# A change to a kernel

A Trainium2 kernel in raw Bass. Each change is traced through the code before it is run; then its result is given, and at the end why.

## The inputs

From the reference program:

~~~python
kernel_name = 'mk_seq_postln_d2_jaxref_r8_fa46b1'
~~~

The reference program's inputs, by name, type and shape:

~~~text
L0_attn_x: float32 [2, 2048, 256]
L0_attn_W_in: float32 [256, 1216]
L0_attn_W_out: float32 [512, 256]
L0_attn_dt_bias: float32 [64]
L0_attn_A_log: float32 [64]
L0_attn_D_param: float32 [64]
L0_attn_B_bias: float32 [64, 64]
L0_attn_C_bias: float32 [64, 64]
L0_attn_rope_freqs: float32 [64, 32]
L0_attn_norm_w: float32 [512]
L0_ffn_gate_w: float32 [256, 8]
L0_ffn_w1: float32 [8, 256, 224]
L0_ffn_w2: float32 [8, 224, 256]
L0_ffn_w3: float32 [8, 256, 224]
L0_ffn_sw1: float32 [256, 224]
L0_ffn_sw2: float32 [224, 256]
L0_ffn_sw3: float32 [256, 224]
L0_ffn_expert_bias: float32 [8]
L1_attn_ln_w: float32 [256]
L1_attn_ln_b: float32 [256]
L1_attn_W_in: float32 [256, 768]
L1_attn_b_in: float32 [768]
L1_attn_W_out: float32 [256, 256]
L1_attn_b_out: float32 [256]
L1_ffn_gate_w: int32 [1024, 256]
L1_ffn_gate_scale: float32 [1024]
L1_ffn_up_w: int32 [1024, 256]
L1_ffn_up_scale: float32 [1024]
L1_ffn_down_w: int32 [256, 1024]
L1_ffn_down_scale: float32 [256]
~~~

## The kernel

This version passes the check below. Parts that the changes do not touch are left out, as marked.

~~~python
import math
from contextlib import ExitStack
import concourse.bass as bass
from concourse import mybir
F32 = mybir.dt.float32
F32R = mybir.dt.float32r
BF16 = mybir.dt.bfloat16
ALU = mybir.AluOpType
ACT = mybir.ActivationFunctionType
BATCH, SEQ, DM = 2, 2048, 256
TOK = BATCH * SEQ
P = 128
KT = DM // P
L = 128
NC = SEQ // L
CT = BATCH * L
NH, HD, NS = 64, 8, 64
DI = NH * HD
NB = 4
HB = NH // NB
NG = HB // 2
NQ = HB // 4
QA = NH // 4
MAGIC = 12582912.0
# ... lines 25 to 27 left out
def at_least(e, sem, t, per, n, beside=None):
    v = t * per + n
    if isinstance(v, int) and v <= 0:
        return
    if beside is not None:
        e.wait_ge(beside, 1)
    e.wait_ge(sem, v)
def spread(ap, n):
    return bass.AP(tensor=ap.tensor, offset=ap.offset, ap=[list(z) for z in ap.ap] + [[0, n]])
def repeat(ap, n):
    pairs = [list(z) for z in ap.ap]
    return bass.AP(tensor=ap.tensor, offset=ap.offset, ap=[pairs[0], [0, n]] + pairs[1:])
def skew(ap, by):
    pairs = [list(z) for z in ap.ap]
    pairs[-2][0] += by
    return bass.AP(tensor=ap.tensor, offset=ap.offset, ap=pairs)
def on_all_partitions(ap):
    return bass.AP(tensor=ap.tensor, offset=ap.offset, ap=[[0, P]] + [list(z) for z in ap.ap])
def two_step_loop(e, body, steps, first=2, last=0):
    for t in range(first):
        body(t, t % 2)
    with e.Fori(first // 2, (steps - last) // 2) as j:
        body(j * 2, 0)
        body(j * 2 + 1, 1)
    for t in range(steps - last, steps):
        body(t, t % 2)
def project_and_decay(nc, held, I, W):
    with ExitStack() as ctx:
        def sb(name, shape, dt=F32):
            return ctx.enter_context(nc.sbuf_tensor("p0_" + name, shape, dt))
        def ps(name, n=512):
            return ctx.enter_context(nc.psum_tensor("p0_" + name, [P, n], F32))
# ... lines 60 to 62 left out
        S = {n: signal(nc, held, "p0_" + n) for n in names}
# ... lines 64 to 69 left out
        bias = sb("bias", [P, NH])
# ... lines 71 to 90 left out
        phi = sb("phi", [NH, CT])
# ... lines 92 to 96 left out
        pieces = sb("pieces", [NH, 2, 3, CT], BF16)
        negs = sb("negs", [NH, 2, 3, CT], BF16)
# ... lines 99 to 106 left out
        wu = sb("wu", [P, 2, BATCH, DI])
# ... lines 108 to 110 left out
        ph_ps = ps("ph_ps")
# ... lines 112 to 116 left out
        def _(e):
# ... lines 118 to 132 left out
            def store(t, p):
# ... lines 134 to 161 left out
            def step(t, p, more=True):
                store(t, p)
                if more:
                    load(t + 2, p)
# ... lines 166 to 181 left out
            def step(t, p):
                if not (isinstance(t, int) and t < 2):
                    at_least(e, stored[p], (t - p) , 8 * NST, 0)
                at_least(e, S["piece_ok"], t, 3, 3)
                e.tensor_tensor(negs[:, p, :, :], repeat(none[:, :], 3), pieces[:, p, :, :], ALU.subtract).then_inc(S["neg_ok"], 1)
                at_least(e, S["u_ok"], t, 2, 2)
                at_least(e, S["w_ok"], t, 1, 1)
                for b in range(BATCH):
                    e.tensor_tensor(wu[:, p, b, :].rearrange("p (h d) -> p h d", d=HD),
                                    u[:, p, b, :].rearrange("p (h d) -> p h d", d=HD),
                                    spread(w[:, b, :], HD), ALU.mult).then_inc(S["wu_ok"], 1)
# ... lines 193 to 271 left out
        def _(e):
            e.wait_ge(S["prep"], 7)
            e.tensor_scalar(nA_bc[:, :], nA_bc[:, :], -1.0, None, ALU.mult).then_inc(S["prep"], 1)
            e.tensor_scalar(nA_hm[:, :], nA_hm[:, :], -1.0, None, ALU.mult).then_inc(S["prep"], 1)
            e.wait_ge(S["prep"], 9)
            def step(t, p):
# ... lines 278 to 318 left out
                e.tensor_tensor(f1[:, :], phi[:, :], pp[:, p, 0, :], ALU.subtract).then_inc(S["f_ok"], 1)
# ... lines 320 to 327 left out
                for n in range(2):
                    e.tensor_tensor(expo[:, n, :, :], cum_ps[:, n * 2 * NH:(n + 1) * 2 * NH].rearrange("p (b h) -> p b h", b=BATCH),
                                    repeat(nA_bc[:, :], BATCH), ALU.mult).then_inc(S["sufA_ok"], 1)
                for b in range(BATCH):
                    at_least(e, S["xs_mm"], t, 2, b + 1)
                    at_least(e, S["dt_ok"], t, 1, 1)
                    e.tensor_tensor(u[:, p, b, :].rearrange("p (h d) -> p h d", d=HD),
                                    xs_ps[b][:, :].rearrange("p (h d) -> p h d", d=HD),
                                    spread(dt[:, b, :], HD), ALU.mult).then_inc(S["u_ok"], 1)
# ... lines 337 to 341 left out
            two_step_loop(e, step, NC)
def state_space_scan(nc, held, I, W):
    T = NB * NC
    with ExitStack() as ctx:
        def sb(name, shape, dt=F32):
# ... lines 347 to 359 stand in the diff
        mask4 = sb("mask4", [P, 4, P], BF16)
        ind = sb("ind", [15, 4])
        turn = sb("turn", [P, 1])
# ... lines 363 to 375 stand in the diff
        wu = sb("wu", [P, 2, BATCH, HB * HD])
        dec = sb("dec", [P, 2, NG * BATCH])
        et = sb("et", [P, 2, CT])
        uexp = sb("uexp", [P, 2, BATCH, HB, 32])
        mg = sb("mg", [P, 2, 512])
        rn = sb("rn", [P, 2, 4, 512])
        ab = sb("ab", [P, 4, 512])
        sn = sb("sn", [P, 2, NG, CT])
        cs = sb("cs", [P, 2, NG, CT])
        pc = sb("pc", [P, 2, 2, CT])
# ... lines 386 to 400 stand in the diff
        def _(e):
            e.dma_start(ident[:, :], I["c_ident"]).then_inc(S["const_in"], 16)
            e.dma_start(maskf[:, :], I["c_mask"]).then_inc(S["const_in"], 16)
            e.dma_start(ind[:, :], I["c_ind"]).then_inc(S["const_in"], 16)
            e.dma_start(turn[:, :], I["c_turn"]).then_inc(S["const_in"], 16)
# ... lines 406 to 479 stand in the diff
            e.memset(quart[:, :], math.pi / 2).then_inc(S["zeroed"], 1)
# ... lines 481 to 539 stand in the diff
                        for half in range(2):
                            m = e.matmul(sc_ps[half][:, (g * 2 + b) * L:(g * 2 + b + 1) * L],
                                         BR[half * 64:half * 64 + 64, 2 * q + g, b * L:(b + 1) * L],
# ... lines 543 to 616 stand in the diff
                e.activation(ab[:, n, :], rn[:, p, n, :], ACT.Abs).then_inc(S["abs_ok"], 1)
            def sines(t, p, n):
                at_least(e, S["prodB"], t, 2 * NG, -2 * NG)
                at_least(e, S["prodC"], t, 2 * NG, -2 * NG)
                e.activation(sn[:, p, 2 * n:2 * n + 2, :].rearrange("p g t -> p (g t)"), rn[:, p, n, :], ACT.Sin,
                             scale=turn[:, :]).then_inc(S["sin_ok"], 1)
# ... lines 623 to 638 stand in the diff
                        shifted(t + 2, q - 2)
                    if q < 3 and ahead:
# ... lines 641 to 649 stand in the diff
            for n in range(4):
                sines(0, 0, n)
# ... lines 652 to 664 stand in the diff
            for k in range(NB):
                e.wait_ge(freq_in[k], 16)
                e.tensor_copy(fa[:, 0, :], freq[:, k, :]).then_inc(S["fq"], 1)
                e.wait_ge(S["fq"], 5 * k + 1)
                e.scalar_tensor_tensor(out=freq[:, k, :], in0=fa[:, 0, :], scalar=less[:, 0:1], in1=freq[:, k, :],
                                       op0=ALU.mult, op1=ALU.add).then_inc(S["fq"], 1)
                e.wait_ge(S["fq"], 5 * k + 2)
                e.tensor_copy(fa[:, 1, :], freq[:, k, :]).then_inc(S["fq"], 1)
                e.wait_ge(S["fq"], 5 * k + 3)
# ... lines 674 to 680 stand in the diff
                          ).then_inc(S["prep"], 1)
# ... lines 682 to 722 stand in the diff
                at_least(e, dec_in[p], t - p, 16, 32)
                at_least(e, S["yi_mm"], t, U, U)
                e.tensor_tensor(yx[:, p, :], yx_ps, et[:, p, :], ALU.mult).then_inc(S["yx_ok"], 1)
                at_least(e, S["yx_ok"], t, 1, 1)
# ... lines 727 to 766 stand in the diff
def norm_tiles(sb, n=""):
    return dict(st=sb(f"ln{n}_st", [P, BATCH, 6]), mv=sb(f"ln{n}_mv", [P, BATCH, 2]), ve=sb(f"ln{n}_ve", [P, BATCH]),
                rs=sb(f"ln{n}_rs", [P, BATCH]), go=sb(f"ln{n}_go", [P, 1]))
def norm_vector(e, S, N, t, src, dst, free):
    at_least(e, S["ln_out"], t, 2, 0)
    for b in range(BATCH):
        e.bn_stats(N["st"][:, b, :], src[:, b, :]).then_inc(S["ln_stat"], 1)
# ... lines 774 to 781 left out
    for b in range(BATCH):
        e.tensor_scalar(dst[:, b, :], src[:, b, :], N["mv"][:, b, 0:1], N["rs"][:, b:b + 1], ALU.subtract, ALU.mult
# ... lines 784 to 787 left out
def tokens_of(ap, t):
    return ap[bass.ds(t, 1), :, :, :].rearrange("c b l d -> (c l) b d")
def turned_of(ap, t):
    return ap[bass.ds(t, 1), :, :, :].rearrange("c p k t -> (c p) k t")
# ... lines 792 to 794 left out
class Phase:
    def __init__(self, nc, ctx, held, prefix, names, pairs):
        self.nc, self.ctx, self.prefix = nc, ctx, prefix
        self.S = {n: signal(nc, held, f"{prefix}_{n}") for n in names.split()}
        for n in pairs.split():
            self.S[n] = [signal(nc, held, f"{prefix}_{n}{p}") for p in range(2)]
    def sb(self, name, shape, dt=F32):
        return self.ctx.enter_context(self.nc.sbuf_tensor(f"{self.prefix}_{name}", shape, dt))
    def ps(self, name):
        return self.ctx.enter_context(self.nc.psum_tensor(f"{self.prefix}_ps_{name}", [P, 512], F32))
def finish_mixer(nc, held, I, W):
    with ExitStack() as ctx:
        F = Phase(nc, ctx, held, "p2", "const_in prep fold xs_mm z_mm silu_ok mix_ok g_ok g2_ok o_mm ms_ok rms_ok xr_ok tr_mm xt_ok "
                  + " ".join(norm_names()), "x_in stored")
        S, sb, ps = F.S, F.sb, F.ps
# ... lines 810 to 832 left out
        def _(e):
# ... lines 834 to 850 left out
            def store(t, p):
                at_least(e, S["ln_out"], t, 2, 2)
                e.dma_start(tokens_of(W["x1"], t), x1[:, p, :, :]).then_inc(S["stored"][p], 16)
                at_least(e, S["xt_ok"], t, 1, 1)
                e.dma_start(turned_of(W["x1T"], t), x1T[:, p, :, :]).then_inc(S["stored"][p], 16)
# ... lines 856 to 863 left out
            def step(t, p):
                at_least(e, S["ms_ok"], t, 1, 1)
                e.tensor_tensor(rms[:, :], ms[:, :], mhalf[:, :], ALU.pow).then_inc(S["rms_ok"], 1)
                norm_pool(e, S, N, t, mhalf)
            two_step_loop(e, step, NC)
        @block.tensor
        def _(e):
# ... lines 871 to 873 left out
            def turn(t, p):
# ... lines 875 to 975 left out
def mixture_of_experts(nc, held, I, W):
    E, HID = 8, 224
    HH = HID // 2
    with ExitStack() as ctx:
        F = Phase(nc, ctx, held, "p3", "const_in prep gate_mm gmax_ok gexp_ok gsum_ok score_ok sb_ok top_ok topi_ok topf_ok eq_ok wt_ok "
                  "wtT_mm wtT_ok sbc_mm xin_ok a_mm b_mm silu_ok h_ok o_mm xr_ok tr_mm xt_ok " + " ".join(norm_names()), "x_in stored")
        S, sb, ps = F.S, F.sb, F.ps
# ... lines 983 to 988 left out
        row = sb("row", [E, E, P])
# ... lines 990 to 1009 left out
        g_ps = ps("g")
        s_ps = [ps(f"s{n}") for n in range(2)]
        a_ps, b_ps = [ps(f"a{n}") for n in range(2)], [ps(f"b{n}") for n in range(2)]
# ... lines 1013 to 1016 left out
        def _(e):
# ... lines 1018 to 1029 left out
            def store(t, p):
                at_least(e, S["ln_out"], t, 2, 2)
                e.dma_start(tokens_of(W["x2"], t), x2[:, p, :, :]).then_inc(S["stored"][p], 16)
# ... lines 1033 to 1059 left out
            def scores(t, x):
                at_least(e, S["wtT_ok"], t, 1, 1)
                at_least(e, S["xin_ok"], t, E, x - 2)
                e.matmul(s_ps[x % 2][:, 0:CT], row[:, x - 1, :], wtT[:, :], start=True, stop=True
                         ).then_inc(S["sbc_mm"], 1)
# ... lines 1065 to 1122 left out
            def step(t, p, last=False):
                for x in range(X):
                    at_least(e, S["a_mm"], t, X, x + 1)
                    at_least(e, S["h_ok"], t, X, x - 1)
                    i = (p + x) % 2
                    e.activation(sa[:, i, :, :].rearrange("p n t -> p (n t)"), a_ps[i][0:HH, :], ACT.Silu).then_inc(S["silu_ok"], 1)
                    if x == 3 and not last:
                        gate(t + 1)
                    if x == 7 and not last:
                        copy_scores(t + 1)
# ... lines 1133 to 1227 left out
def key_value_product(nc, held, I, W):
    with ExitStack() as ctx:
        F = Phase(nc, ctx, held, "p4", "const_in prep hn_tr hT_ok q_mm q_ok q_rot q_done k_mm v_mm kb_ok vb_ok k_rot kr_ok kk_ok kn_ok "
                  "kv_ok A_mm A_ok A_out " + " ".join(norm_names()), "x_in stored")
        S, sb, ps = F.S, F.sb, F.ps
# ... lines 1233 to 1251 left out
        kk = sb("kk", [P, DM])
# ... lines 1253 to 1279 left out
            def store(t, p):
                at_least(e, S["q_done"], t, 2, 2)
                e.dma_start(turned_of(W["q"], t), qo[:, p, :, :]).then_inc(S["stored"][p], 16)
# ... lines 1283 to 1293 left out
            def step(t, p, last=False):
                if not last:
                    norm_pool(e, S, N, t + 1, mhalf)
                at_least(e, S["kk_ok"], t, 2, 2)
                at_least(e, S["A_mm"], t, 1, 0)
                e.tensor_tensor(kni[:, :], kn[:, :], mhalf[:, :], ALU.pow).then_inc(S["kn_ok"], 1)
# ... lines 1300 to 1450 left out
def output_and_ffn(nc, held, I, W):
    HI = 1024
    NI = HI // P
    NU = NI // 2
    with ExitStack() as ctx:
        F = Phase(nc, ctx, held, "p5", "const_in prep deq WA_ok Y_mm s1_ok xr_ok tr_mm xt_ok xh_ok xl_ok g_mm u_mm silu_ok h_ok hh_ok hl_ok "
                  "o_mm xm_ok xs_ok kept "
                  + " ".join(norm_names()) + " " + " ".join("b" + n for n in norm_names()), "x_in stored")
        S, sb, ps = F.S, F.sb, F.ps
# ... lines 1460 to 1463 left out
        wg, wu, wd = sb("wg", [P, KT, HI]), sb("wu", [P, KT, HI]), sb("wd", [P, NI, DM])
        gs, us = sb("gs", [P, NI]), sb("us", [P, NI])
        ds = sb("ds", [P, DM])
# ... lines 1467 to 1489 left out
        g_ps, u_ps = [ps(f"g{n}") for n in range(2)], [ps(f"u{n}") for n in range(2)]
# ... lines 1491 to 1493 left out
        def _(e):
# ... lines 1495 to 1509 left out
            def store(t, p):
                at_least(e, S["bln_out"], t, 2, 2)
                e.dma_start(W["out"].rearrange("b (c l) d -> c b l d", l=L)[bass.ds(t, 1), :, :, :].rearrange("c b l d -> (c l) b d"),
                            x4[:, p, :, :]).then_inc(S["stored"][p], 16)
# ... lines 1514 to 1560 left out
        def _(e):
# ... lines 1562 to 1572 left out
            def turn(t, p):
# ... lines 1574 to 1604 left out
            def step(t, p, last=False):
                later = not (isinstance(t, int) and t == 0)
# ... lines 1607 to 1664 left out
        def _(e):
# ... lines 1666 to 1717 left out
            def step(t, p, last=False):
                later = not (isinstance(t, int) and t == 0)
# ... lines 1720 to 1723 left out
                if later:
# ... lines 1725 to 1729 left out
                if later:
# ... lines 1731 to 1735 left out
            with e.Fori(1, NC // 2 - 1) as j:
# ... lines 1737 to 1742 left out
def build(nc, I, out):
    def scratch(name, shape, dt=F32):
        return nc.dram_tensor("scratch_" + name, shape, dt, kind="Internal").ap()
    W = {"bc": scratch("bc", (NC, 192, CT)), "phi": scratch("phi", (NC, 3, NH, CT), BF16),
# ... lines 1747 to 1753 stand in the diff
    for phases in ((project_and_decay, state_space_scan), (finish_mixer, mixture_of_experts), (key_value_product, output_and_ffn)):
        held = []
        for phase in phases:
            phase(nc, held, I, W)
        nc.clear_and_free_semaphores(held)
        nc.all_engine_barrier()
def laid_out(x):
# ... lines 1761 to 1763 left out
    A["xT"] = np.ascontiguousarray(x["L0_attn_x"].reshape(TOK, DM).T)
# ... lines 1765 to 1772 left out
    A["A_hm"] = x["L0_attn_A_log"].reshape(QA, 4).T.reshape(NH, 1)
# ... lines 1774 to 1793 left out
    freq = np.zeros((NB, P, NG, P), f)
    less = np.zeros((P, 2), f)
    for n, (i, j) in enumerate(pairs):
        less[n * HB:(n + 1) * HB, 0] = -1.0 if j >= 1 else 0.0
        less[n * HB:(n + 1) * HB, 1] = -1.0 if j >= 2 else 0.0
        for h in range(NH):
            k, g, half = h // HB, h % HB // 2, h % 2
# ... lines 1801 to 1803 left out
    freq = freq.reshape(NB, P, NG * P)
    A["freq"] = freq
    beta = np.zeros((NB, P, 4, NG), f)
    for n, b in enumerate((x["L0_attn_B_bias"], x["L0_attn_C_bias"])):
        for h in range(NH):
            k, g, half = h // HB, h % HB // 2, h % 2
# ... lines 1810 to 1825 left out
    cols = np.concatenate([e, o, o, e, rest])
# ... lines 1827 to 1848 left out
    arrays, I = {}, {}
    for name, a in laid_out({k: _np.asarray(v) for k, v in inputs.items()}).items():
        arrays[f"in_{name}"] = a
        I[name] = nc.dram_tensor(f"in_{name}", a.shape, _mybir.dt.from_np(a.dtype), kind="ExternalInput").ap()
# ... lines 1853 to 1856 left out
~~~

## The check

Each version is built for the chip and then run in the instruction-level simulator with its race detector on. The run must end, and the outputs must be finite and agree with the reference within bounds. A version can fail by a data race, a semaphore race, a deadlock, NaN or inf, wrong values, a read of memory that it has not written, or a refusal by the build. The simulator fills memory that was never written with NaN and refuses most reads of bytes that still belong to an earlier tile.

## Change 1, to the kernel above

~~~diff
--- before.py
+++ after.py
@@ -347,13 +347,13 @@
             return ctx.enter_context(nc.sbuf_tensor("p1_" + name, shape, dt))
         def ps(name):
             return ctx.enter_context(nc.psum_tensor("p1_ps_" + name, [P, 512], F32))
-        names = ("const_in fq freq_out prep zeroed ph_mm mg_ok rn_ok abs_ok sin_ok cos_ok prodC rotC prodB rotB tr_mm bt_ok sc_mm g_mm d_ok "
-                 "m_ok yi_mm yx_mm ns_mm ustage st_dec st_ok yx_ok y_ok").split()
+        names = ("const_in beta_in bc_in bcp_ok fq prep zeroed ph_mm mg_ok rn_ok abs_ok sin_ok cos_ok prodC rotC prodB rotB tr_mm bt_ok "
+                 "sc_mm g_mm d_ok m_ok yi_mm yx_mm ns_mm ustage st_dec st_ok yx_ok y_ok").split()
         S = {n: signal(nc, held, "p1_" + n) for n in names}
         def sem2(n):
             return [signal(nc, held, f"p1_{n}{p}") for p in range(2)]
         freq_in = [signal(nc, held, f"p1_freq_in{k}") for k in range(NB)]
-        trig_in, rot_in, dec_in, y_out = sem2("trig_in"), sem2("rot_in"), sem2("dec_in"), sem2("y_out")
+        trig_in, rest_in, dec_in, y_out = sem2("trig_in"), sem2("rest_in"), sem2("dec_in"), sem2("y_out")
         ident = sb("ident", [P, P])
         identb = sb("identb", [P, P], BF16)
         maskf = sb("maskf", [P, P])
@@ -363,13 +363,11 @@
         quart = sb("quart", [P, 1])
         one = sb("one", [P, HD])
         phi = sb("phi", [P, 2, CT], BF16)
-        fp = sb("fp", [P, 2, NG * P], BF16)
-        freq = sb("freq", [P, NB, NG * P])
         fa = sb("fa", [P, 2, NG * P], BF16)
-        fo = sb("fo", [P, NB, NG * P], BF16)
+        fp = sb("fp", [P, NB, NG * P], BF16)
         less = sb("less", [P, 2])
-        beta = sb("beta", [P, 2, 4, NG])
-        bc = sb("bc", [P, 2, 4, CT])
+        beta = sb("beta", [P, NB, 4, NG])
+        bc = sb("bc", [P, 4, CT])
         GR = sb("GR", [15, 2, 4, NQ * CT], BF16)
         GL = sb("GL", [15, 2, NQ * CT], BF16)
         u_in = sb("u_in", [P, 2, BATCH, HB * HD])
@@ -386,15 +384,16 @@
         pb = sb("pb", [P, 2, 2, CT])
         CR = sb("CR", [P, NG, CT])
         BR = sb("BR", [P, NG, CT])
-        BT = sb("BT", [P, 2, 4, P])
+        BT = sb("BT", [P, NQ, 4, P])
         D = sb("D", [P, 4, 512])
-        M = sb("M", [P, 4, 512])
-        ST = sb("ST", [P, NQ, BATCH, 2, 32])
+        M = sb("M", [P, 2 * NQ, 512])
+        ST = sb("ST", [P, NB, NQ, BATCH, 2, 32])
         yx = sb("yx", [P, 2, CT])
         y = sb("y", [P, 2, CT])
-        ph_ps, bt_ps, y_ps, ns_ps = (ps(n) for n in ("ph", "bt", "y", "ns"))
+        freq = sn[:, :, :, :].rearrange("p a g t -> p (a g t)").rearrange("p (k n) -> p k n", k=NB)
+        c_ps, b_ps, turn_ps, y_ps, ns_ps, g_ps = (ps(n) for n in ("c", "b", "turn", "y", "ns", "g"))
         yi_ps, yx_ps = y_ps[:, 0:CT], y_ps[:, CT:2 * CT]
-        g_ps, sc_ps = ([ps(f"{n}{i}") for i in range(2)] for n in ("g", "sc"))
+        sc_ps = [ps(f"sc{i}") for i in range(2)]
         block = ctx.enter_context(nc.Block())
         U = NQ * BATCH
         @block.sync
@@ -406,74 +405,69 @@
             e.dma_start(less[:, :], I["c_less"]).then_inc(S["const_in"], 16)
             for k in range(NB):
                 e.dma_start(freq[:, k, :], I["freq"][k, :, :]).then_inc(freq_in[k], 16)
-            for k in range(NB):
-                e.wait_ge(S["fq"], 5 * k + 5)
-                e.dma_start(W["freq"][k, :, :], fo[:, k, :]).then_inc(S["freq_out"], 16)
-            e.wait_ge(S["freq_out"], 16 * NB)
+            e.dma_start(beta[:, :, :, :], I["beta"].rearrange("k p a g -> p k a g")).then_inc(S["beta_in"], 16)
             e.wait_ge(S["prep"], 5)
-            def store(t, p):
-                e.dma_start(W["y"][bass.ds(t, 1), :, :].rearrange("c r t -> (c r) t"), y[:, p, :]).then_inc(y_out[p], 16)
-            def load_trig(k, c, t, p):
+            def store(p, k, c):
+                e.dma_start(W["y"][bass.ds(c + k * NC, 1), :, :].rearrange("c r t -> (c r) t"), y[:, p, :]).then_inc(y_out[p], 16)
+            def load_bc(c):
+                at_least(e, S["bcp_ok"], c, 2, 0)
+                for n, row in ((1, 32), (0, 0), (2, 96), (3, 128)):
+                    for h in range(2):
+                        e.dma_start(bc[h * 64:(h + 1) * 64, n, :],
+                                    W["bc"][bass.ds(c, 1), row:row + 64, :].rearrange("c r t -> (c r) t")).then_inc(S["bc_in"], 16)
+            def load_trig(t, k, c):
+                p = k % 2
                 at_least(e, S["ph_mm"], t, 4, -4)
                 cc = bass.ds(c, 1)
                 for a, r in enumerate((3, 3, 2)):
-                    src = W["phi"].rearrange("c a (k h) t -> c a k h t", k=NB)[cc, a, :, :, :][:, bass.ds(k, 1), :, :]
-                    src = src.rearrange("c k h t -> (c k h) t")
+                    src = W["phi"].rearrange("c a (k h) t -> c a k h t", k=NB)[cc, a, k, :, :]
+                    src = src.rearrange("c h t -> (c h) t")
                     e.dma_start(phi[48 * a:48 * a + HB * r, p, :],
                                 bass.AP(tensor=src.tensor, offset=src.offset, ap=[[0, r]] + [list(z) for z in src.ap])
                                 ).then_inc(trig_in[p], 16)
-                e.dma_start(fp[:, p, :], W["freq"][bass.ds(k, 1), :, :].rearrange("k r m -> (k r) m")).then_inc(trig_in[p], 16)
-            def load_rest(k, c, t, p):
-                kk, cc = bass.ds(k, 1), bass.ds(c, 1)
-                at_least(e, S["rotB"], t, NG, -NG)
-                at_least(e, S["rotC"], t, NG, -NG)
-                for n, row in ((1, 32), (0, 0), (2, 96), (3, 128)):
-                    for h in range(2):
-                        e.dma_start(bc[h * 64:(h + 1) * 64, p, n, :],
-                                    W["bc"][cc, row:row + 64, :].rearrange("c r t -> (c r) t")).then_inc(rot_in[p], 16)
-                e.dma_start(beta[:, p, :, :], I["beta"][kk, :, :, :].rearrange("k p a g -> (k p) a g")).then_inc(rot_in[p], 16)
+            def load_rest(t, k, c):
+                p = k % 2
+                cc = bass.ds(c, 1)
                 at_least(e, S["g_mm"], t, U, -U, S["prep"])
                 for a in range(3):
                     e.dma_start(GR[a:a + 1, p, :, :],
-                                W["pieces"][cc, a, :, :].rearrange("c (h k q) t -> c k h (q t)", h=4, k=NB)[:, kk, :, :]
-                                .rearrange("c k h n -> (c k) h n")).then_inc(rot_in[p], 16)
+                                W["pieces"][cc, a, :, :].rearrange("c (h k q) t -> c k h (q t)", h=4, k=NB)[:, k, :, :]).then_inc(rest_in[p], 16)
                     e.dma_start(GL[3 + 4 * a:7 + 4 * a, p, :],
-                                W["negs"][cc, a, :, :].rearrange("c (h k q) t -> c k h (q t)", h=4, k=NB)[:, kk, :, :]
-                                .rearrange("c k h n -> (c k h) n")).then_inc(rot_in[p], 16)
+                                W["negs"][cc, a, :, :].rearrange("c (h k q) t -> c k h (q t)", h=4, k=NB)[:, k, :, :]
+                                .rearrange("c h n -> (c h) n")).then_inc(rest_in[p], 16)
                 at_least(e, S["ustage"], t, U, -U)
                 at_least(e, S["ns_mm"], t, NQ, -NQ)
-                e.dma_start(u_in[:, p, :, :], W["u"][cc, :, :, :].rearrange("c b l (k d) -> c k l b d", k=NB)[:, kk, :, :, :]
-                            .rearrange("c k l b d -> (c k l) b d")).then_inc(rot_in[p], 16)
-                e.dma_start(wu[:, p, :, :], W["wu"][cc, :, :, :].rearrange("c b l (k d) -> c k l b d", k=NB)[:, kk, :, :, :]
-                            .rearrange("c k l b d -> (c k l) b d")).then_inc(rot_in[p], 16)
-            def load_last(t, p):
+                e.dma_start(u_in[:, p, :, :], W["u"][cc, :, :, :].rearrange("c b l (k d) -> c k l b d", k=NB)[:, k, :, :, :]
+                            .rearrange("c l b d -> (c l) b d")).then_inc(rest_in[p], 16)
+                e.dma_start(wu[:, p, :, :], W["wu"][cc, :, :, :].rearrange("c b l (k d) -> c k l b d", k=NB)[:, k, :, :, :]
+                            .rearrange("c l b d -> (c l) b d")).then_inc(rest_in[p], 16)
+            def load_last(t, k, c):
+                p = k % 2
                 at_least(e, S["y_ok"], t, 1, -1)
                 if not (isinstance(t, int) and t < 2):
-                    store(t - 2, p)
-                tt = bass.ds(t, 1)
+                    store(p, (k + 2) % NB, c if k >= 2 else c - 1)
+                tt = bass.ds(c + k * NC, 1)
                 e.dma_start(dec[:, p, :], W["dec"][tt, :, :].rearrange("c p n -> (c p) n")).then_inc(dec_in[p], 16)
                 e.dma_start(et[:, p, :], W["et"][tt, :, :].rearrange("c p n -> (c p) n")).then_inc(dec_in[p], 16)
-            load_trig(0, 0, 0, 0)
-            load_rest(0, 0, 0, 0)
-            for c in range(1, 4):
-                load_trig(0, c, c, c % 2)
-                load_last(c - 1, (c - 1) % 2)
-                load_rest(0, c, c, c % 2)
-            with e.Fori(2, NC // 2) as j:
-                for p in range(2):
-                    load_trig(0, j * 2 + p, j * 2 + p, p)
-                    load_last(j * 2 + p - 1, 1 - p)
-                    load_rest(0, j * 2 + p, j * 2 + p, p)
-            with e.Fori(1, NB) as k:
-                with e.Fori(0, NC // 2) as j:
-                    for p in range(2):
-                        load_trig(k, j * 2 + p, k * NC + j * 2 + p, p)
-                        load_last(k * NC + j * 2 + p - 1, 1 - p)
-                        load_rest(k, j * 2 + p, k * NC + j * 2 + p, p)
-            load_last(T - 1, 1)
+            def step(t, k, c):
+                load_trig(t, k, c)
+                if not (isinstance(t, int) and t == 0):
+                    load_last(t - 1, (k + 3) % NB, c if k else c - 1)
+                load_rest(t, k, c)
+                if k == 2 and not (isinstance(c, int) and c == NC - 1):
+                    load_bc(c + 1)
+            load_bc(0)
+            for k in range(NB):
+                step(k, k, 0)
+            with e.Fori(1, NC - 1) as c:
+                for k in range(NB):
+                    step(c * NB + k, k, c)
+            for k in range(NB):
+                step(T - NB + k, k, NC - 1)
+            load_last(T - 1, NB - 1, NC - 1)
             for p in range(2):
                 at_least(e, S["y_ok"], T, 1, p - 1)
-                store(T - 2 + p, p)
+                store(p, NB - 2 + p, NC - 1)
                 e.wait_ge(y_out[p], 16 * T // 2)
         @block.gpsimd
         def _(e):
@@ -481,59 +475,73 @@
             e.memset(one[:, :], 1.0).then_inc(S["zeroed"], 1)
             e.memset(GL[:, :, :], 1.0).then_inc(S["prep"], 1)
             e.memset(uexp[:, :, :, :, :], 0.0).then_inc(S["zeroed"], 1)
-            e.memset(ST[:, :, :, :, :], 0.0).then_inc(S["zeroed"], 1)
+            e.memset(ST[:, :, :, :, :, :], 0.0).then_inc(S["zeroed"], 1)
             e.wait_ge(S["zeroed"], 4)
             def stage_u(t, p, q, b):
-                at_least(e, rot_in[p], t - p, 8 * 17, 16 * 17)
+                at_least(e, rest_in[p], t - p, 8 * 8, 16 * 8)
                 at_least(e, S["yi_mm"], t, U, -U)
                 e.tensor_tensor(skew(uexp[:, p, b, 4 * q:4 * q + 4, 0:HD], HD),
                                 u_in[:, p, b, q * 32:(q + 1) * 32].rearrange("p (h d) -> p h d", d=HD),
                                 repeat(one[:, :], 4), ALU.mult).then_inc(S["ustage"], 1)
-            def step(t, p):
+            def step(t, k, c):
+                p = k % 2
                 for g in range(NG):
                     at_least(e, S["prodC"], t, 2 * NG, 2 * g + 2)
-                    at_least(e, S["yx_mm"], t, U, g // 2 * 2 + 2 - U)
+                    at_least(e, S["yx_mm"], t, U, g // 4 * 4 + 4 - U)
                     at_least(e, S["sc_mm"], t, U, g // 2 * 2 + 2 - U)
                     e.tensor_tensor(CR[:, g, :], pc[:, g % 2, 0, :], pc[:, g % 2, 1, :], ALU.add).then_inc(S["rotC"], 1)
                     at_least(e, S["prodB"], t, 2 * NG, 2 * g + 2)
                     at_least(e, S["tr_mm"], t, NG, g + 1 - NG)
                     e.tensor_tensor(BR[:, g, :], pb[:, g % 2, 0, :], pb[:, g % 2, 1, :], ALU.add).then_inc(S["rotB"], 1)
                     stage_u(t, p, g // 2, g % 2)
-            two_step_loop(e, step, T)
+            for k in range(NB):
+                step(k, k, 0)
+            with e.Fori(1, NC - 1) as c:
+                for k in range(NB):
+                    step(c * NB + k, k, c)
+            for k in range(NB):
+                step(T - NB + k, k, NC - 1)
         @block.tensor
         def _(e):
             e.wait_ge(S["prep"], 5)
             e.wait_ge(S["zeroed"], 4)
             e.wait_ge(S["const_in"], 80)
-            def phases(t, p, n):
+            e.wait_ge(S["fq"], 5 * NB)
+            def phases(t, k, n):
+                p = k % 2
                 if n == 0:
-                    at_least(e, trig_in[p], t - p, 32, 64)
+                    at_least(e, trig_in[p], t - p, 24, 48)
                 at_least(e, S["rn_ok"], t, 4, n)
                 for g in range(2):
-                    m = e.matmul(ph_ps[:, g * CT:(g + 1) * CT], fp[:, p, (2 * n + g) * P:(2 * n + g + 1) * P], phi[:, p, :],
+                    m = e.matmul(turn_ps[:, g * CT:(g + 1) * CT], fp[:, k, (2 * n + g) * P:(2 * n + g + 1) * P], phi[:, p, :],
                                  start=True, stop=True)
                 m.then_inc(S["ph_mm"], 1)
             def turned(t, q):
+                if isinstance(t, int):
+                    e.wait_ge(S["rn_ok"], min(4 * t + q + 6, 4 * T))
+                else:
+                    at_least(e, S["rn_ok"], t, 4, q + 6)
+                at_least(e, S["bt_ok"], t, NQ, q)
                 for g in (2 * q, 2 * q + 1):
                     at_least(e, S["rotB"], t, NG, g + 1)
-                    at_least(e, S["bt_ok"], t, NQ, q)
                     for b in range(BATCH):
-                        m = e.transpose(bt_ps[:, (g % 2 * 2 + b) * P:(g % 2 * 2 + b + 1) * P],
+                        m = e.transpose(turn_ps[:, (g % 2 * 2 + b) * P:(g % 2 * 2 + b + 1) * P],
                                         BR[:, g, b * L:(b + 1) * L], ident[:, :])
                     m.then_inc(S["tr_mm"], 1)
-            def exponents(t, p, q, halves=(0, 1)):
-                for half in halves:
-                    n = 2 * q + half
-                    at_least(e, rot_in[p], t - p, 8 * 17, 16 * 17)
-                    at_least(e, S["d_ok"], t, U, n - 1)
-                    e.matmul(g_ps[half][:, :], identb[:, :], mask4[:, :, :].rearrange("p h l -> p (h l)"), start=True, stop=False)
-                    for b in range(BATCH):
-                        cols = slice(q * CT + b * L, q * CT + b * L + L)
-                        m = e.matmul(g_ps[half][:, :].rearrange("p (g b l) -> p g b l", g=2, b=BATCH)[:, :, b, :], GL[:, p, cols],
-                                     GR[:, p, half:4:2, cols], start=False, stop=(b == 1))
-                    m.then_inc(S["g_mm"], 1)
+            def exponents(t, p, q, half):
+                n = 2 * q + half
+                if n == 0:
+                    at_least(e, rest_in[p], t - p, 8 * 8, 16 * 8)
+                at_least(e, S["d_ok"], t, U, n)
+                e.matmul(g_ps[:, :], identb[:, :], mask4[:, :, :].rearrange("p h l -> p (h l)"), start=True, stop=False)
+                for b in range(BATCH):
+                    cols = slice(q * CT + b * L, q * CT + b * L + L)
+                    m = e.matmul(g_ps[:, :].rearrange("p (g b l) -> p g b l", g=2, b=BATCH)[:, :, b, :], GL[:, p, cols],
+                                 GR[:, p, half:4:2, cols], start=False, stop=(b == 1))
+                m.then_inc(S["g_mm"], 1)
             def scores(t, q):
                 at_least(e, S["rotC"], t, NG, 2 * q + 2)
+                at_least(e, S["rotB"], t, NG, 2 * q + 2)
                 at_least(e, S["m_ok"], t, U, 2 * q)
                 for g in range(2):
                     for b in range(BATCH):
@@ -543,74 +551,100 @@
                                          CR[half * 64:half * 64 + 64, 2 * q + g, b * L:(b + 1) * L], start=True, stop=True)
                             if g and b:
                                 m.then_inc(S["sc_mm"], 1)
-            def of_state(t, q, b, g):
-                if q == 0 and b == 0 and g == 0:
-                    at_least(e, S["st_ok"], t, 2, 0)
-                    at_least(e, S["y_ok"], t, 1, 0)
-                m = e.matmul(yx_ps[32 * q:32 * q + 32, b * L:(b + 1) * L], ST[:, q, b, g, :],
+            def of_state(k, q, b, g):
+                m = e.matmul(yx_ps[32 * q:32 * q + 32, b * L:(b + 1) * L], ST[:, k, q, b, g, :],
                              CR[:, 2 * q + g, b * L:(b + 1) * L], start=(g == 0), stop=(g == 1))
                 if g:
                     m.then_inc(S["yx_mm"], 1)
+            def of_chunk(p, q, b, h):
+                m = e.matmul(yi_ps[32 * q:32 * q + 32, b * L:(b + 1) * L], uexp[:, p, b, 4 * q + h, :],
+                             M[:, 2 * q + h % 2, (h // 2 * 2 + b) * L:(h // 2 * 2 + b + 1) * L], start=(h == 0), stop=(h == 3))
+                if h == 3:
+                    m.then_inc(S["yi_mm"], 1)
             def new_state(t, p, q):
+                at_least(e, S["bt_ok"], t, NQ, q + 1)
                 if q == 0:
                     at_least(e, S["st_ok"], t, 2, 0)
-                at_least(e, S["bt_ok"], t, NQ, q + 1)
                 for g in range(2):
                     for b in range(BATCH):
-                        m = e.matmul(ns_ps[:, ((q * 2 + b) * 2 + g) * 16:((q * 2 + b) * 2 + g) * 16 + 16], BT[:, q % 2, g * 2 + b, :],
+                        m = e.matmul(ns_ps[:, ((q * 2 + b) * 2 + g) * 16:((q * 2 + b) * 2 + g) * 16 + 16], BT[:, q, g * 2 + b, :],
                                      wu[:, p, b, (2 * q + g) * 16:(2 * q + g) * 16 + 16], start=True, stop=True)
                 m.then_inc(S["ns_mm"], 1)
-            def of_chunk(t, p, q, b, h):
-                if h == 0:
-                    at_least(e, S["ustage"], t, U, 2 * q + b + 1)
-                    at_least(e, S["m_ok"], t, U, 2 * q + 2)
-                m = e.matmul(yi_ps[32 * q:32 * q + 32, b * L:(b + 1) * L], uexp[:, p, b, 4 * q + h, :],
-                             M[:, 2 * (q % 2) + h % 2, (h // 2 * 2 + b) * L:(h // 2 * 2 + b + 1) * L], start=(h == 0), stop=(h == 3))
-                if h == 3:
-                    m.then_inc(S["yi_mm"], 1)
-            def outputs(state, chunk):
+            def first_outputs(t, p, k):
+                at_least(e, S["ustage"], t, U, 4)
+                at_least(e, S["m_ok"], t, U, 4)
                 for b in range(BATCH):
                     for h in range(4):
-                        if chunk:
-                            of_chunk(*chunk, b, h)
-                        if state and h % 2:
-                            of_state(*state, b, h // 2)
-            def step(t, p, ahead=2):
+                        for i in range(2):
+                            of_chunk(p, i, b, h)
+                        if h % 2:
+                            for i in range(2):
+                                of_state(k, 2 + i, b, h // 2)
+            def last_outputs(t, p):
+                at_least(e, S["ustage"], t, U, U)
+                at_least(e, S["m_ok"], t, U, U)
+                for b in range(BATCH):
+                    for h in range(4):
+                        for i in range(2):
+                            of_chunk(p, 2 + i, b, h)
+            def state_outputs(t, k):
+                at_least(e, S["y_ok"], t, 1, 0)
+                at_least(e, S["st_ok"], t, 2, -2 * NB + 2)
+                for b in range(BATCH):
+                    for g in range(2):
+                        for i in range(2):
+                            of_state(k, i, b, g)
+            def step(t, k, c, ahead=2):
+                p = k % 2
+                later = not (isinstance(t, int) and t == 0)
                 for q in range(NQ):
-                    before = (t, p, q - 1) if q else (None if isinstance(t, int) and t == 0 else (t - 1, 1 - p, NQ - 1))
+                    exponents(t, p, q, 0)
                     turned(t, q)
-                    exponents(t, p, q)
+                    exponents(t, p, q, 1)
+                    scores(t, q)
+                    at_least(e, S["bt_ok"], t, NQ, q + 1)
                     if q < 2 and ahead:
-                        phases(t + 1, 1 - p, q + 2)
+                        phases(t + 1, (k + 1) % NB, q + 2)
                     elif q >= 2 and ahead == 2:
-                        phases(t + 2, p, q - 2)
-                    scores(t, q)
-                    outputs((t, q) if q else None, before)
-                    if q == 1:
-                        outputs((t, 0), None)
+                        phases(t + 2, (k + 2) % NB, q - 2)
+                    if q == 0 and later:
+                        new_state(t - 1, 1 - p, NQ - 1)
+                    if q == 1 and later:
+                        last_outputs(t - 1, 1 - p)
+                    if q == 2:
                         new_state(t, p, 0)
-                    if q:
-                        new_state(t, p, q)
+                        new_state(t, p, 1)
+                        state_outputs(t, k)
+                    if q == 3:
+                        new_state(t, p, 2)
+                        first_outputs(t, p, k)
             for n in range(4):
                 phases(0, 0, n)
             for n in range(2):
                 phases(1, 1, n)
-            step(0, 0)
-            step(1, 1)
-            with e.Fori(1, T // 2 - 1) as j:
-                step(j * 2, 0)
-                step(j * 2 + 1, 1)
-            step(T - 2, 0, 1)
-            step(T - 1, 1, 0)
-            outputs(None, (T - 1, 1, NQ - 1))
+            for k in range(NB):
+                step(k, k, 0)
+            with e.Fori(1, NC - 1) as c:
+                for k in range(NB):
+                    step(c * NB + k, k, c)
+            for k in range(NB):
+                step(T - NB + k, k, NC - 1, min(2, NB - 1 - k))
+            new_state(T - 1, 1, NQ - 1)
+            last_outputs(T - 1, 1)
         @block.scalar
         def _(e):
             e.wait_ge(S["zeroed"], 4)
             e.wait_ge(S["const_in"], 80)
+            def held_bc(c):
+                at_least(e, S["bc_in"], c, 128, 128)
+                at_least(e, S["prodC"], c, 2 * NG * NB, 0)
+                e.activation(c_ps[:, :], bc[:, 2:4, :].rearrange("p a t -> p (a t)"), ACT.Copy).then_inc(S["bcp_ok"], 1)
+                at_least(e, S["prodB"], c, 2 * NG * NB, 0)
+                e.activation(b_ps[:, :], bc[:, 0:2, :].rearrange("p a t -> p (a t)"), ACT.Copy).then_inc(S["bcp_ok"], 1)
             def shifted(t, n):
                 at_least(e, S["ph_mm"], t, 4, n + 1)
                 at_least(e, S["rn_ok"], t, 4, n - 1)
-                e.activation(mg[:, n % 2, :], ph_ps[:, :], ACT.Copy, bias=MAGIC).then_inc(S["mg_ok"], 1)
+                e.activation(mg[:, n % 2, :], turn_ps[:, :], ACT.Copy, bias=MAGIC).then_inc(S["mg_ok"], 1)
             def magnitude(t, p, n):
                 at_least(e, S["rn_ok"], t, 4, n + 1)
                 at_least(e, S["cos_ok"], t, 4, n - 3)
@@ -623,16 +657,18 @@
                 at_least(e, S["abs_ok"], t, 4, n + 1)
                 e.activation(cs[:, p, 2 * n:2 * n + 2, :].rearrange("p g t -> p (g t)"), ab[:, n, :], ACT.Sin,
                              bias=quart[:, :], scale=-TWO_PI).then_inc(S["cos_ok"], 1)
-            def step(t, p, ahead=2):
+            def decays(t, n):
+                at_least(e, S["g_mm"], t, U, n + 1)
+                at_least(e, S["m_ok"], t, U, n - 3)
+                e.activation(D[:, n % 4, :], g_ps[:, :], ACT.Exp).then_inc(S["d_ok"], 1)
+            def step(t, k, c, ahead=2):
+                p = k % 2
                 for q in range(NQ):
-                    for b in range(BATCH):
-                        n = 2 * q + b
-                        at_least(e, S["g_mm"], t, U, n + 1)
-                        at_least(e, S["m_ok"], t, U, n - 3)
-                        e.activation(D[:, n % 4, :], g_ps[b][:, :], ACT.Exp).then_inc(S["d_ok"], 1)
+                    decays(t, 2 * q)
                     at_least(e, S["tr_mm"], t, NG, 2 * q + 2)
-                    at_least(e, S["ns_mm"], t, NQ, q - 1)
-                    e.activation(BT[:, q % 2, :, :].rearrange("p a n -> p (a n)"), bt_ps[:, :], ACT.Copy).then_inc(S["bt_ok"], 1)
+                    at_least(e, S["ns_mm"], t, NQ, q - 3)
+                    e.activation(BT[:, q, :, :].rearrange("p a n -> p (a n)"), turn_ps[:, :], ACT.Copy).then_inc(S["bt_ok"], 1)
+                    decays(t, 2 * q + 1)
                     if q < 2 and ahead:
                         shifted(t + 1, q + 2)
                     elif q >= 2 and ahead == 2:
@@ -641,9 +677,12 @@
                         magnitude(t + 1, 1 - p, q + 1)
                     elif q == 3 and ahead == 2:
                         magnitude(t + 2, p, 0)
+                    if k == NB - 1 and q == 2 and not (isinstance(c, int) and c == NC - 1):
+                        held_bc(c + 1)
                     if q % 2 and ahead:
                         for n in (q - 1, q):
                             sines(t + 1, 1 - p, n)
+            held_bc(0)
             for n in range(4):
                 shifted(0, n)
                 magnitude(0, 0, n)
@@ -652,13 +691,13 @@
             shifted(1, 0)
             magnitude(1, 1, 0)
             shifted(1, 1)
-            step(0, 0)
-            step(1, 1)
-            with e.Fori(1, T // 2 - 1) as j:
-                step(j * 2, 0)
-                step(j * 2 + 1, 1)
-            step(T - 2, 0, 1)
-            step(T - 1, 1, 0)
+            for k in range(NB):
+                step(k, k, 0)
+            with e.Fori(1, NC - 1) as c:
+                for k in range(NB):
+                    step(c * NB + k, k, c)
+            for k in range(NB):
+                step(T - NB + k, k, NC - 1, min(2, NB - 1 - k))
         @block.vector
         def _(e):
             e.wait_ge(S["const_in"], 80)
@@ -674,7 +713,7 @@
                 e.scalar_tensor_tensor(out=freq[:, k, :], in0=fa[:, 1, :], scalar=less[:, 1:2], in1=freq[:, k, :],
                                        op0=ALU.mult, op1=ALU.add).then_inc(S["fq"], 1)
                 e.wait_ge(S["fq"], 5 * k + 4)
-                e.tensor_copy(fo[:, k, :], freq[:, k, :]).then_inc(S["fq"], 1)
+                e.tensor_copy(fp[:, k, :], freq[:, k, :]).then_inc(S["fq"], 1)
             e.tensor_copy(GR[:, :, :, :].rearrange("p a h n -> p (a h) n")[:, 0:4, :], spread(ind[:, :], NQ * CT)
                           ).then_inc(S["prep"], 1)
             e.tensor_copy(GR[:, :, :, :].rearrange("p a h n -> p (a h) n")[:, 4:8, :], spread(ind[:, :], NQ * CT)
@@ -682,41 +721,47 @@
             e.tensor_copy(mask4[:, :, :], repeat(maskf[:, :], 4)).then_inc(S["prep"], 1)
             e.tensor_copy(identb[:, :], ident[:, :]).then_inc(S["prep"], 1)
             e.wait_ge(S["zeroed"], 4)
+            e.wait_ge(S["beta_in"], 16)
             def trig(t, p, n):
                 at_least(e, S["mg_ok"], t, 4, n + 1)
                 at_least(e, S["abs_ok"], t, 4, n - 7)
                 at_least(e, S["sin_ok"], t, 4, n - 7)
-                e.scalar_tensor_tensor(out=rn[:, p, n, :], in0=mg[:, n % 2, :], scalar=MAGIC, in1=ph_ps[:, :],
+                e.scalar_tensor_tensor(out=rn[:, p, n, :], in0=mg[:, n % 2, :], scalar=MAGIC, in1=turn_ps[:, :],
                                        op0=ALU.subtract, op1=ALU.subtract).then_inc(S["rn_ok"], 1)
-            def products(t, p, g):
-                at_least(e, S["cos_ok"], t, 4, g // 2 + 1)
-                at_least(e, S["sin_ok"], t, 4, g // 2 + 1)
-                at_least(e, rot_in[p], t - p, 8 * 17, 16 * 17)
+            def products(t, k, c, g):
+                p = k % 2
+                if g % 2 == 0:
+                    at_least(e, S["cos_ok"], t, 4, g // 2 + 1)
+                    at_least(e, S["sin_ok"], t, 4, g // 2 + 1)
+                if k == 0 and g == 0:
+                    at_least(e, S["bcp_ok"], c, 2, 1)
                 at_least(e, S["rotC"], t, NG, g - 1)
                 for n, tr in ((2, cs), (3, sn)):
-                    e.scalar_tensor_tensor(out=pc[:, g % 2, n - 2, :], in0=bc[:, p, n, :], scalar=beta[:, p, n, g:g + 1],
+                    e.scalar_tensor_tensor(out=pc[:, g % 2, n - 2, :], in0=c_ps[:, (n - 2) * CT:(n - 1) * CT], scalar=beta[:, k, n, g:g + 1],
                                            in1=tr[:, p, g, :], op0=ALU.add, op1=ALU.mult).then_inc(S["prodC"], 1)
+                if k == 0 and g == 0:
+                    at_least(e, S["bcp_ok"], c, 2, 2)
                 at_least(e, S["rotB"], t, NG, g - 1)
                 for n, tr in ((0, cs), (1, sn)):
-                    e.scalar_tensor_tensor(out=pb[:, g % 2, n, :], in0=bc[:, p, n, :], scalar=beta[:, p, n, g:g + 1],
+                    e.scalar_tensor_tensor(out=pb[:, g % 2, n, :], in0=b_ps[:, n * CT:(n + 1) * CT], scalar=beta[:, k, n, g:g + 1],
                                            in1=tr[:, p, g, :], op0=ALU.add, op1=ALU.mult).then_inc(S["prodB"], 1)
             def decayed(t, n):
                 at_least(e, S["sc_mm"], t, U, n + 1)
                 at_least(e, S["d_ok"], t, U, n + 1)
-                at_least(e, S["yi_mm"], t, U, n // 2 * 2 - 2)
-                e.tensor_tensor(M[:, n % 4, :], sc_ps[n % 2][:, :], D[:, n % 4, :], ALU.mult).then_inc(S["m_ok"], 1)
-            def new_state(t, p):
+                at_least(e, S["yi_mm"], t, U, n // 4 * 4 + 4 - U)
+                e.tensor_tensor(M[:, n, :], sc_ps[n % 2][:, :], D[:, n % 4, :], ALU.mult).then_inc(S["m_ok"], 1)
+            def new_state(t, p, k):
                 at_least(e, dec_in[p], t - p, 16, 32)
                 at_least(e, S["yx_mm"], t, U, U)
                 for h in range(2):
                     r = slice(h * 64, h * 64 + 64)
-                    e.tensor_tensor(state_blocks(r, h), state_blocks(r, h),
+                    e.tensor_tensor(state_blocks(k, r, h), state_blocks(k, r, h),
                                     spread(dec[r, p, :].rearrange("p (n e) -> p n e", e=2), HD), ALU.mult).then_inc(S["st_dec"], 1)
                 at_least(e, S["ns_mm"], t, NQ, NQ)
                 at_least(e, S["st_dec"], t, 2, 2)
                 for h in range(2):
                     r = slice(h * 64, h * 64 + 64)
-                    e.tensor_tensor(state_blocks(r, h), state_blocks(r, h),
+                    e.tensor_tensor(state_blocks(k, r, h), state_blocks(k, r, h),
                                     ns_ps[r, 0:NQ * BATCH * 32].rearrange("p (n e d) -> p n e d", e=2, d=16)[:, :, :, h * HD:(h + 1) * HD],
                                     ALU.add).then_inc(S["st_ok"], 1)
             def outputs(t, p):
@@ -727,40 +772,41 @@
                 if not (isinstance(t, int) and t < 2):
                     at_least(e, y_out[p], t - p, 8, 0)
                 e.tensor_tensor(y[:, p, :], yi_ps, yx[:, p, :], ALU.add).then_inc(S["y_ok"], 1)
-            def state_blocks(r, h):
-                return skew(ST[r, :, :, :, h * HD:(h + 1) * HD].rearrange("p q b e d -> p (q b) e d"), 16)
-            def step(t, p, ahead=2):
+            def state_blocks(k, r, h):
+                return skew(ST[r, k, :, :, :, h * HD:(h + 1) * HD].rearrange("p q b e d -> p (q b) e d"), 16)
+            def step(t, k, c, ahead=2):
+                p = k % 2
                 later = not (isinstance(t, int) and t == 0)
                 for q in range(NQ):
-                    products(t, p, 2 * q)
-                    products(t, p, 2 * q + 1)
+                    products(t, k, c, 2 * q)
+                    if q < 3 and ahead:
+                        trig(t + 1, 1 - p, q + 1)
+                    elif q == 3 and ahead == 2:
+                        trig(t + 2, p, 0)
+                    products(t, k, c, 2 * q + 1)
+                    if q == 2 and later:
+                        outputs(t - 1, 1 - p)
                     if q:
-                        if q == 1 and later:
-                            outputs(t - 1, 1 - p)
                         decayed(t, 2 * q - 2)
                         decayed(t, 2 * q - 1)
                     elif later:
                         decayed(t - 1, 2 * NQ - 2)
                         decayed(t - 1, 2 * NQ - 1)
-                    if q < 3 and ahead:
-                        trig(t + 1, 1 - p, q + 1)
-                    elif q == 3 and ahead == 2:
-                        trig(t + 2, p, 0)
-                    if q == 0 and later:
-                        new_state(t - 1, 1 - p)
+                    if q == 1 and later:
+                        new_state(t - 1, 1 - p, (k + 3) % NB)
             for n in range(4):
                 trig(0, 0, n)
             trig(1, 1, 0)
-            step(0, 0)
-            step(1, 1)
-            with e.Fori(1, T // 2 - 1) as j:
-                step(j * 2, 0)
-                step(j * 2 + 1, 1)
-            step(T - 2, 0, 1)
-            step(T - 1, 1, 0)
+            for k in range(NB):
+                step(k, k, 0)
+            with e.Fori(1, NC - 1) as c:
+                for k in range(NB):
+                    step(c * NB + k, k, c)
+            for k in range(NB):
+                step(T - NB + k, k, NC - 1, min(2, NB - 1 - k))
             decayed(T - 1, 2 * NQ - 2)
             decayed(T - 1, 2 * NQ - 1)
-            new_state(T - 1, 1)
+            new_state(T - 1, 1, NB - 1)
             outputs(T - 1, 1)
 def norm_names():
     return "ln_stat ln_mv ln_var ln_rs ln_out".split()
@@ -1747,7 +1793,7 @@
          "pieces": scratch("pieces", (NC, 3, NH, CT), BF16), "negs": scratch("negs", (NC, 3, NH, CT), BF16),
          "dec": scratch("dec", (NB * NC, P, NG * BATCH)), "et": scratch("et", (NB * NC, P, CT)),
          "u": scratch("u", (NC, BATCH, L, DI)), "wu": scratch("wu", (NC, BATCH, L, DI)),
-         "freq": scratch("freq", (NB, P, NG * P), BF16), "y": scratch("y", (NB * NC, P, CT)),
+         "y": scratch("y", (NB * NC, P, CT)),
          "x1": scratch("x1", (NC, BATCH, L, DM)), "x1T": scratch("x1T", (NC, P, KT, CT)),
          "x2": scratch("x2", (NC, BATCH, L, DM)), "q": scratch("q", (NC, P, KT, CT)), "A": scratch("A", (P, KT * BATCH)),
          "out": out}
~~~

### Trace

1. The hunks, in order.
 - Names: drops `freq_out`, adds `beta_in`, `bc_in`, `bcp_ok`; `rot_in` becomes `rest_in`.
 - Tiles: `fp` becomes NB slots, `fo` goes, `beta` gets NB slots, `bc` one, `BT` 4, `M` 8, `ST` gains an NB dim; `freq` becomes a view of `sn`.
 - PSUM: `c`, `b`, `turn`, `y`, `ns`, `g`, two `sc`.
 - Sync: the order turns chunk-major (t = 4c+k), with `load_bc`, `load_trig`, `load_rest`, `load_last`.
 - Pool: new `yx_mm` and `rest_in` counts.
 - Tensor: `turn_ps` serves phases and transposes; one `g_ps`; the output groups are split.
 - Scalar: `held_bc` and `decays`. Vector: reordered step, products from PSUM. Build: `W["freq"]` goes.

2. Space. PSUM holds 6 + 2 = 8 banks of 2 KiB, exactly all of them. SBUF per partition: freq −16 KiB, fo −8, fp +4, bc −4, BT +4, M +8, ST +6, beta about +0.25. Usage shrinks.

3. `freq` over `sn`: 2·8·256 = 4096 floats equals 4·1024. Can `sines` overwrite `freq` early? `sines` follows `shifted`, which waits on `ph_mm`, and tensor waits `e.wait_ge(S["fq"], 5 * NB)` = 20 before its first phase. The last `fp` copy is the 20th increment, so every `freq` use is over, and `fp` is written before it is read. Closed.

4. Load counts. `load_rest` issues 3·2+2 = 8 DMAs, 128; the wait is 64(t−p)+128: t=0 gives 128, t=2 gives 256, t=63 gives 64·62+128 = 4096 for 32 loads. `load_trig` has 3 DMAs: 24(t−p)+48 fits. `bc` has 8: 128c+128 fits. Can loads of t+2 satisfy the wait of t? They first wait `g_mm` ≥ 8(t+1), behind `exponents(t)`, which already saw the full count. Pool's first `stage_u` of t waits the same total, so its later waits are redundant. The slot reuse also waits `ustage` 8(t+1) and `ns_mm` 4(t+1), both covering step t. `beta` has its own semaphore, waited at 16.

5. Source indices. `(k + 3) % NB, c if k else c - 1` names step t−1; the inner `(k + 2) % NB, c if k >= 2 else c - 1` names t−2. At t=61: k=1, c=15; its `load_last(60, 0, 15)` stores t=58 as k=2, c=14, correct. The last stores are k=2,3, c=15. All rows are c + k·NC, as before. The integer k drops a dim and the rearranges match the ranks.

6. `bc` and its PSUM copies. `load_bc(c+1)` waits `bcp_ok` ≥ 2(c+1), both copies of c read. `held_bc(c+1)` waits `prodC` and `prodB` ≥ 64(c+1); a step adds 16, four steps 64, so the vector has read chunk c out of both banks. Products wait 2c+1 and 2c+2 at k=0, g=0. Ranges: `held_bc` 0..15 and `load_bc` 0..15.

7. Could that block? Scalar stops in step t (k=3), q=2 until `products(t, 7)` at vector q=3. Before that the vector needs `trig(t+2, 0)`, whose `shifted(t+2, 0)` the scalar issues just ahead of `held_bc`. `decayed(t, 3)` needs `d_ok` 8t+4, given at scalar q=1; `outputs(t-1)` needs tensor q=1; `phases(t+2, 0)` needs `bt_ok` 4t+3 and `d_ok` 8t+5, both before `held_bc`. `products(t, 6)` needs sines issued in step t−1. It proceeds.

8. `turn_ps`. Phases before `turned(t, q)` total 4t+6+q, and it waits `rn_ok` for exactly that: t=0: 6, 7, 8, 9; t=63 is clamped to 256, all trigs. Phases then wait `bt_ok` 4t+q+1, so the scalar has read the transposes, and `rn_ok` 4t+n for the earlier trig. Scalar and vector reads are ordered by `mg_ok`. Does `trig(t+1, q+1)` come before what depends on it? It sits between the products of vector quarter q; its `shifted` is in scalar q−1, or q=3 of t−1. No cycle.

9. `g_ps`: each exponent waits `d_ok` 8t+n, the previous read complete. `D` reuse waits `m_ok` 8t+n−3, correct for four slots; `decays(t, 2)` needs `decayed(t-1, 6)`, in vector q=0. `sc_ps` waits `m_ok` 8t+2q, all earlier reads.

10. `M`, `uexp`, `CR`, `BR`. `yi_mm` rises by 4 in `first_outputs` (q 0,1) and 4 in `last_outputs` (q 2,3). `decayed` waits 8t−4 for n<4 and 8t for n≥4: exactly the readers of those slots. `CR` waits 8t−4 for g<4 (from `state_outputs`) and 8t for the rest; `sc_mm` covers the scores on both `CR` and `BR`, and `tr_mm` the transposes of `BR`. `ustage` 8t+4 covers q 0,1.

11. `y_ps` is one bank for `yi` and `yx`. The Trainium skill's PSUM page says `first_mm` clears bits across the bank in the quadrants written, so two open groups in one quadrant would lose sums. `first_outputs` interleaves chunk groups in quadrants 0,1 with state groups in quadrants 2,3; `state_outputs` uses 0,1 alone, `last_outputs` 2,3 alone. No quadrant has two open groups. Vector reads come after `yi_mm` 8t and, through the earlier `new_state`, `yx_mm` 8t; the next writes wait `y_ok` ≥ t. No bank collision.

12. State. `of_state` at t reads `ST[k]` last written by step t−4; the wait `st_ok` 2t−6 = 2(t−3) covers it. For t ≤ 3 the memset, waited by `zeroed` 4, supplies zeros. The vector updates after `yx_mm` 8t. `ns_ps` is rewritten at q=2 only after `st_ok` 2t, from vector q=1; `new_state(t-1, 3)` runs at tensor q=0, before the vector needs `ns_mm` 4t. `BT` slot q waits `ns_mm` 4t+q−3, which is its previous reader.

13. `load_last(t)` refills `dec` and `et` after `y_ok` t−1, which is step t−2 done; `y` reuse waits 8(t−p), one store per earlier use. Operands: each product has one PSUM input, and ScalarE writes fp32 to PSUM, both legal. GpSimd touches no PSUM.

14. Tails: `min(2, NB - 1 - k)` gives 2, 2, 1, 0 at t = 60..63 on tensor, scalar and vector alike; phases end at (63, 3), and decays, state and outputs of 63 are flushed. Part of the scalar's ahead branches is left out; the printed part agrees.

15. The riskiest new access is the shared `turn_ps`, closed by the `rn_ok` wait 4t+q+6 and the `bt_ok` wait before phases; the next is `held_bc`, closed by `prodC`/`prodB` at 64c. No fault stands, so a pass is forecast.

Verdict before the run: it passes the check (chance of passing: 88 in 100).

### Result

The version passed the check.

## Why change 1 passed

A near version deadlocked:

~~~text
DeadlockException: Deadlock detected!
simulate(): machine quiescent with 5 timeline(s) still parked — deadlock:
  Core 0: ACT waits for PE, PE waits for SP, SP waits for ACT.
  The program has branches, so an instruction said to be still to come may never run.
  Core 0: ACT is stuck at I-5461 (EventSemaphore, just before kernel.py:647): p1_ph_mm (Sem146) is 20 and must be >= 21. PE I-3230 (Matmult, kernel.py:516) would add 1, but comes 2 instructions after I-3228, where PE is stuck; 27 more instructions would add to it.
[cut]
~~~

From that version to this one:

~~~diff
--- before.py
+++ after.py
@@ -455,5 +455,5 @@
                     load_last(t - 1, (k + 3) % NB, c if k else c - 1)
                 load_rest(t, k, c)
-                if k == 0 and not (isinstance(c, int) and c == NC - 1):
+                if k == 2 and not (isinstance(c, int) and c == NC - 1):
                     load_bc(c + 1)
             load_bc(0)
~~~

The most fragile place is where the sync queue issues `load_bc(c + 1)`. That call holds the whole queue at `at_least(e, S["bcp_ok"], c, 2, 0)`, called with c+1, until both copies of `held_bc(c)` are done. The scalar engine issues `held_bc(c)` in step 4c−1 at q=2, just after `shifted(t + 2, q - 2)`, which for that step is `shifted(4c+1, 0)`. That needs `phases(4c+1, 0)`, which waits `trig_in[1]` for `load_trig` of step 4c+1. So this load must be issued before the hold.

With `if k == 2`, the sync queue has issued `load_trig` for 4c+1 and 4c+2 by then. `load_rest` of 4c+2 has also waited `g_mm` for step 4c, which needs scalar decays issued after `held_bc(c)`. The `bcp_ok` count is therefore already reached.

With `k == 0` and c=1, the hold comes at t=4, before `load_trig` of step 5. The message fits: `p1_ph_mm` is 20 and must be ≥ 21, which is 4·5+1, the wait of `shifted(5, 0)`. ACT waits for PE, PE for SP, SP for ACT. The message does not name PE's or SP's semaphore; `trig_in[1]` and `bcp_ok` are likely. The rule comes from the code: an in-order queue must not wait on a result that needs a load queued behind that wait.

On a chip. No chip run of this version is shown, and a pass in the simulator leaves that open.

The trace in hindsight. The forecast was right. One remark is false, in step 14; the rest of the trace holds. Steps 6 and 7 came nearest to deciding it. Step 6 counted the `bcp_ok`, `prodC` and `prodB` waits correctly, and step 7 traced whether `held_bc` can block the scalar, vector and tensor engines. Step 7 listed `bt_ok` 4t+3 and `d_ok` 8t+5 for `phases(t+2, 0)` but left out its `trig_in` wait, so the sync queue's position in the ring was never tested. Step 15 called the shared `turn_ps` riskiest; the near run shows that the place of `load_bc` was at least as delicate. Step 14 said that part of the scalar's ahead branches is left out; that is false, since the two lines the diff skips, `shifted(t + 2, q - 2)` and `if q < 3 and ahead:`, are printed in the kernel, and its conclusion on the tails stands. The pass settles for this run that no engine stays blocked around `held_bc` and that the tails agree.

To carry over. When a change adds a waiting load to an in-order DMA queue, trace what the awaited instruction's engine must finish first, and check that every load it needs is issued ahead of that wait.
